# A change to a kernel

A Trainium2 kernel in raw Bass. Each change is traced through the code before it is run; then its result is given, and at the end why.

## The inputs

From the reference program:

~~~python
kernel_name = 'mk_early_fusion_d1_tok_img1024_r4_623484'
~~~

The reference program's inputs, by name, type and shape:

~~~text
x: float32 [64, 3, 96, 96]
txt: float32 [64, 32, 256]
L0_tok_W_lin: float32 [256, 768]
L0_tok_b_lin: float32 [256]
L0_tok_class_token: float32 [1, 1, 256]
L0_tok_position_embeddings: float32 [1, 37, 256]
L0_attn_w_qkv: float32 [256, 768]
L0_attn_w_out: float32 [256, 256]
L0_attn_b_out: float32 [256]
L0_ffn_norm1_w: float32 [256]
L0_ffn_Wq: float32 [256, 256]
L0_ffn_Wk: float32 [256, 64]
L0_ffn_Wv: float32 [256, 64]
L0_ffn_Wo: float32 [256, 256]
L0_ffn_norm2_w: float32 [256]
L0_ffn_router_w: float32 [256, 8]
L0_ffn_router_b: float32 [8]
L0_ffn_W1: float32 [8, 256, 1024]
L0_ffn_b1: float32 [8, 1024]
L0_ffn_W2: float32 [8, 256, 1024]
L0_ffn_b2: float32 [8, 1024]
L0_ffn_W3: float32 [8, 1024, 256]
L0_ffn_b3: float32 [8, 256]
~~~

## The kernel

This version passes the check below. Parts that the changes do not touch are left out, as marked.

~~~python
import numpy as np
import concourse.bass as bass
from concourse import mybir
from contextlib import ExitStack, contextmanager
F32 = mybir.dt.float32
BF16 = mybir.dt.bfloat16
U32 = mybir.dt.uint32
F32R = mybir.dt.float32r
ALU = mybir.AluOpType
ACT = mybir.ActivationFunctionType
AX = mybir.AxisListType
B = 64
D = 256
KC = D // 128
# ... lines 15 to 19 left out
SP_ = SEQ + 1
ROWS = B * SP_
NT = ROWS // 128
# ... lines 23 to 29 left out
E = 8
FF = 1024
FC = FF // 128
WP = FC
W3P = 4
EARLY = 3
R = 256
SIX = 6
MT = 7 * SIX
FULL = MT // SIX * (SIX - 1)
HALF = MT // SIX
EXTRA = 3
NGRP = B // 2
TM = 64
TR = SP_ - TM
CW = G * TM
RW = G * SP_
# ... lines 47 to 57 stand in the diff
def pairs(eng, lo, hi):
    with eng.Fori(0, (hi - lo) // 2) as p:
# ... lines 60 to 74 left out
        self.eng, self.sem, self.per_tile, self.n = eng, sem, per_tile, per_tile
# ... lines 76 to 83 left out
EMB = (0, 17, 16, 1, 18) + tuple(range(2, 16))
# ... lines 85 to 105 left out
PAIRS = tuple(range(15)) + (None,) + tuple(range(15, 26)) + (None,) + tuple(range(26, NGRP)) + (None,)
TAILS = tuple(c for c, g in enumerate(PAIRS) if g is None)
def tail_rows(c):
    lo = TAILS.index(c) * 128
    cuts = sorted({lo, lo + 128, -(-lo // TR) * TR, (lo + 128) // TR * TR})
    return [(r - lo, q - lo, r // TR, -(-q // TR), r % TR, q - (q - 1) // TR * TR) for r, q in zip(cuts, cuts[1:])]
def hu_loads(c):
    return 2 if PAIRS[c] is not None else len(tail_rows(c))
def hu_loaded(c):
# ... lines 115 to 120 stand in the diff
            n1w, wq, wk, wv, wo, n2w, n2c, rw, rb, w1, b1, w2, b2, w3, b3, route_h, expert_h, out):
    ctx = ExitStack()
# ... lines 123 to 127 left out
    xs_d = dram("xs_d", [XROWS, XC])
# ... lines 129 to 132 left out
    with ctx:
        def sb(name, shape, dt=F32):
            return ctx.enter_context(nc.sbuf_tensor(name, shape, dt))
# ... lines 136 to 144 left out
        def sem(name):
            return ctx.enter_context(nc.semaphore(name))
        bank = [ctx.enter_context(nc.psum_tensor(f"bank{i}", [128, 512], F32)) for i in range(8)]
# ... lines 148 to 163 left out
        ident = sb("ident", [128, 128])
# ... lines 165 to 178 left out
        wo_sb = sb("wo_sb", [128, KC, D])
        n2w_sb = sb("n2w_sb", [128, D])
        rw_sb = sb("rw_sb", [128, KC, E])
        rwn_sb = sb("rwn_sb", [128, KC, E])
# ... lines 183 to 190 left out
        ones_b = sb("ones_b", [128, 128], BF16)
        expc = sb("expc", [128, E + 72 + 48 + 6 + E + ZR + NT])
        rev = E + 72 + 48 + 6
        pad_rows, row_numbers = rev + E, rev + E + ZR
        zero = sb("zero", [128, ZR, XC])
# ... lines 196 to 201 left out
        s_zeroed = sem("s_zeroed")
# ... lines 203 to 258 left out
        og = [carve(region_b, 128, 2, D // 2) for s in range(4)]
# ... lines 260 to 265 left out
        b_xt, b_rope, b_qa, b_qb, b_ea, b_kb, b_eb, b_s, b_p, b_e, b_t, b_pt, b_pv, b_on = (
# ... lines 267 to 269 left out
        r_s, r_mx, r_p, r_e, r_t, r_pt, r_pv, r_rc, r_on = (
            sem(n) for n in ("r_s", "r_mx", "r_p", "r_e", "r_t", "r_pt", "r_pv", "r_rc", "r_on"))
        r_st = sem("r_st")
        region_c = [mem, 0]
        at = [carve(region_c, 128, 2 * D) for s in range(2)]
        sq = carve(region_c, 128, D)
        hur = [carve(region_c, 128, 2 * D) for s in range(2)]
        resc = [carve(region_c, 128, D) for s in range(2)]
        ac = carve(region_c, 128, D)
        region_c[1] = KC * 2 * FF
        img = carve(region_c, 128, RING, 2, XC)
        ms = sb("ms", [128, NT])
        mse = sb("mse", [128, NT])
        rms = sb("rms", [128, NT])
        c_in = sem("c_in")
        c_hu = [sem(f"c_hu{s}") for s in range(2)]
# ... lines 286 to 291 stand in the diff
        oh = sb("oh", [128, 2, NT, E])
        eq = sb("eq", [128, NT, E])
        om_b = sb("om_b", [128, NT, E], BF16)
        acc_f = sb("acc_f", [128, E])
        acc_b = sb("acc_b", [128, E], BF16)
# ... lines 297 to 302 left out
        g_om, g_pre, g_td, g_ex, g_sl, g_idx, g_meta, g_acc, g_tot, g_ms, g_r = (
            sem(n) for n in ("g_om", "g_pre", "g_td", "g_ex", "g_sl", "g_idx", "g_meta", "g_acc", "g_tot", "g_ms",
                             "g_r"))
        count = sb("count", [128, E])
        cmp = sb("cmp", [128, 2, E, 36])
        ntile = sb("ntile", [128, 2, E])
        single = sb("single", [1, E])
        tend = sb("tend", [1, 2, E])
        jump = sb("jump", [1, E])
        ecmp = sb("ecmp", [1, FULL + EXTRA, E])
        erow_f = sb("erow_f", [1, FULL + EXTRA])
        eidx = sb("eidx", [1, FULL + EXTRA])
# ... lines 315 to 317 left out
        hval = sb("hval", [1, 2, HALF, E + 2 * EXTRA])
        hsum = sb("hsum", [1, 2, HALF])
        eighth = sb("eighth", [1, 4])
# ... lines 321 to 329 stand in the diff
        b2s = [carve(region_m, 128, FC) for s in range(2)]
        b3s = [carve(region_m, 128, D) for s in range(2)]
# ... lines 332 to 354 left out
        def stored(eng, sems, lo, hi, each=1):
# ... lines 356 to 365 left out
        def _(sp):
            def load_a(n):
# ... lines 368 to 373 stand in the diff
                for h in range(2):
                    sp.dma_start(us_w[:, 2 * j + 34 * h:2 * j + 34 * h + 2, :], usl[s][h * B:(h + 1) * B])\
# ... lines 376 to 379 left out
            for dst, src in FIRST[:2]:
                sp.dma_start(dst, src).then_inc(s_first, 16)
# ... lines 382 to 388 left out
            for dst, src in CONSTS:
                sp.dma_start(dst, src).then_inc(s_const, 16)
# ... lines 391 to 394 left out
            for j in range(WT):
# ... lines 396 to 398 left out
                    store_l(j - 4)
                if j == 4:
# ... lines 401 to 412 stand in the diff
                store_l(j)
            sp.wait_ge(l_st[0], 32 * (WT // 2 + 1))
            sp.wait_ge(l_st[1], 32 * (WT // 2))
            sp.wait_ge(l_sl, 32)
            def load_b(g, s):
                need(sp, b_xt, g - 1)
                sp.dma_start(xg[s][:], us_v[:, bass.ds(2 * g, 2), :]).then_inc(b_in[s], 16)
            def store_r(r):
                sp.wait_ge(r_on, r + 1)
                for n in range(4):
                    dst = ar_d[(4 * r + n) * TR:(4 * r + n + 1) * TR, :].rearrange("t (j c) -> j t c", j=4)
                    sp.dma_start(dst, og_r[32 * n:32 * n + 4 * TR, :]).then_inc(r_st, 16)
            def load_hu(c):
                s, g = c % 2, PAIRS[c]
                need(sp, c_res, c - 1)
                if g is not None:
                    for m in range(2):
                        sp.dma_start(hur[s][m * TM:(m + 1) * TM, :], hu_w[2 * g + m, 0:TM, :]).then_inc(c_hu[s], 16)
                else:
                    for lo, hi, b0, b1_, t0, t1 in tail_rows(c):
                        sp.dma_start(hur[s][lo:hi, :], hu_w[b0:b1_, TM + t0:TM + t1, :]).then_inc(c_hu[s], 16)
            def load_tail(c):
                n = TAILS.index(c)
                sp.wait_ge(r_st, 64 * quads_before(c))
                if n:
                    sp.wait_ge(c_tr, TAILS[n - 1] + 1)
                sp.dma_start(ac, ar_d[n * 128:(n + 1) * 128, :]).then_inc(c_in, 16)
# ... lines 440 to 446 left out
            sp.wait_ge(l_hu[1], 32 * (WT // 2))
            load_b(2, 0)
# ... lines 449 to 470 stand in the diff
                return sp.value_load(eidx_f[0:1, bass.ds(j, 1)], min_val=0, max_val=E - 1)
            def load_w12(j, s):
                ex = expert(j)
                for n, w in enumerate((w1, w2)):
                    sp.dma_start(w12[s][:, n * KC:(n + 1) * KC, :],
                                 w[bass.ds(ex, 1), :, :].rearrange("o (c p) f -> (o p) c f", p=128))\
                      .then_inc(m_w12[s], 16)
            def load_x(j, s, rows):
                ex = expert(j)
                at = sp.value_load(row_f[0:1, bass.ds(j, 1)], min_val=0, max_val=XROWS - R)
                sp.dma_start(xm[s][:, 0:rows // 128, :],
                             xs_d[bass.ds(at, rows), :].rearrange("(m p) n -> p m n", p=128)).then_inc(m_x[s], 16)
                sp.dma_start(b1s[s][:], b1[bass.ds(ex, 1), :, :].rearrange("o p c -> (o p) c")).then_inc(m_w[s], 16)
                sp.dma_start(b2s[s][:], b2[bass.ds(ex, 1), :, :].rearrange("o p c -> (o p) c")).then_inc(m_w[s], 16)
# ... lines 485 to 492 left out
            def load_m(j, s, rows):
                sp.wait_ge(m_hT, FC * (j - 1))
                sp.wait_ge(m_meta, j - 1)
                apart(sp)
# ... lines 497 to 506 stand in the diff
                j, s = slot(p, k)
                if isinstance(j, int) and j < 2:
# ... lines 509 to 515 left out
            for s in range(2):
                sp.wait_ge(o_st[s], sent_before(HALF, 0, s))
        @block.tensor
        def _(pe):
# ... lines 520 to 523 left out
            def transposes(dst, src):
                for c in range(KC):
                    last = pe.transpose(dst[:, c * 128:(c + 1) * 128], src[:, c * 128:(c + 1) * 128], ident[:])
                return last
            def embed(n):
                s = n % 2
                ps = psE[embed_bank(n)]
# ... lines 531 to 534 left out
                pe.matmul(ps, erow[s][:, 0:128], erow[s][:, 128:], start=False, stop=True).then_inc(a_emb, 1)
# ... lines 536 to 604 left out
            psA, psB, psX = bank[0], bank[1], bank[0]
# ... lines 606 to 620 left out
            def taken(c):
                if c == 0:
                    pe.wait_ge(c_h2, 1)
                elif c > 0:
                    pe.wait_ge(c_b1, c)
# ... lines 626 to 638 left out
            def scores(g, s, u):
# ... lines 640 to 647 left out
                ps = psS[u % 2][:, 0:CW]
# ... lines 649 to 696 left out
            def c_turns(c):
                pe.wait_ge(b_pt, min(4 * (c + 2) + 1, 4 * NGRP))
                need(pe, c_ev, c)
                if c < NT and PAIRS[c] is not None:
                    g = PAIRS[c]
                    pe.wait_ge(b_on, 2 * (g + 1))
                    turned = psP[:, 0:D].rearrange("p (h m t) -> p h m t", h=2, m=2)
                    for m in range(2):
                        last = pe.transpose(turned[:, :, m, :], og[g % 4][:, m, :], ident[:])
                elif c < NT:
                    pe.wait_ge(c_in, 16 * (TAILS.index(c) + 1))
                    last = transposes(psP[:, 0:D], ac)
                if c:
# ... lines 710 to 719 stand in the diff
                if n:
                    pe.wait_ge(g_acc, n)
                    last = pe.matmul(dst.rearrange("p (t e) -> p t e", e=E), ones_b[:],
                                     acc_b[:].unsqueeze(1).to_broadcast([128, size, E]),
                                     start=False, stop=(size == 1), skip_group_check=True)
                for t in range(size - 1):
                    rest = size - 1 - t
                    last = pe.matmul(dst[:, (t + 1) * E:].rearrange("p (t e) -> p t e", e=E), ones_b[:],
                                     om_b[:, lo + t:lo + t + 1, :].to_broadcast([128, rest, E]),
                                     start=False, stop=(rest == 1), skip_group_check=True)
                return last
            def c_products(c):
                pe.wait_ge(c_ev, c + 1)
                taken(c - 1)
                if c < NT:
                    for k in range(KC):
                        last = pe.matmul(psB[:, 0:D], at[c % 2][:, k * 128:(k + 1) * 128], wo_sb[:, k, :],
                                         start=(k == 0), stop=(k == KC - 1))
                if c:
# ... lines 739 to 747 stand in the diff
                if n > 1:
# ... lines 749 to 787 left out
            project_a(0)
# ... lines 789 to 801 stand in the diff
            psH = [bank[2 + k] for k in range(4)]
            psY = [bank[6], bank[7]]
# ... lines 804 to 818 left out
            def m_up(p, q):
# ... lines 820 to 822 left out
                for k in range(FC):
                    pe.wait_ge(m_wlo, WP * j + k + 1)
# ... lines 825 to 853 left out
        def _(act):
            psT = [bank[2][:, 0:D], bank[3][:, 0:D]]
            psE = [bank[0][:, 0:D], bank[1][:, 0:D]]
            def h0_out(n):
                act.wait_ge(a_emb, n + 1)
                e, ps = EMB[n], psE[embed_bank(n)]
# ... lines 860 to 886 left out
            def a_turned(*pair):
                act.wait_ge(a_tr, pair[-1] + 1)
                need(act, a_mm, pair[0])
                turned = bank[2][:, :].rearrange("p (s n) -> p s n", s=2)
                half_ = slice(0, 2) if len(pair) == 2 else slice(pair[0] % 2, pair[0] % 2 + 1)
                act.copy(xnT[:, half_, :], turned[:, half_, :]).then_inc(a_xnT, len(pair))
            def qkv_out(a):
                s, i = a % 2, tile_of(a)
                ps = bank[4 + 2 * s]
# ... lines 896 to 969 left out
            psA, psB, psP, psR = bank[0], bank[1], bank[6], bank[7]
# ... lines 971 to 1000 left out
            def tail_exp(r):
                act.wait_ge(r_p, r + 1)
                p = p_r[:].rearrange("p g k -> p (g k)")
                act.activation(p, p, ACT.Exp, scale=float(HD) ** -0.5).then_inc(r_e, 1)
            def tail_pT(r):
                act.wait_ge(r_t, r + 1)
                need(act, r_pv, r)
                act.copy(pT_r[:].rearrange("p g q -> p (g q)"), psR[0:SP_, :]).then_inc(r_pt, 1)
            def c_out(c):
                act.wait_ge(c_tr, c + 1)
                need(act, c_mm, c - 1)
                if c == 0:
                    act.wait_ge(l_hu[0], 32 * (WT // 2 + 1))
                    act.wait_ge(l_hu[1], 32 * (WT // 2))
                cols = slice(0 if c < NT else D, 2 * D if c else D)
                act.copy(at[c % 2][:, cols], psP[:, cols]).then_inc(c_ev, 1)
            def c_copy(i):
                act.wait_ge(c_x2, i + 1)
                act.copy(img[:, ring(i), 1, 0:D], img[:, ring(i), 0, 0:D]).then_inc(c_img, 1)
            def c_square(i):
                act.wait_ge(c_h2, i + 1)
                need(act, c_sq, i)
                act.activation(sq[:], img[:, ring(i), 0, 0:D], ACT.Square, scale=float(D) ** -0.5,
                               accum_out=ms[:, i:i + 1])\
                   .then_inc(c_sq, 1)
            def weights(n):
                lo, hi = GROUPS[n]
                act.wait_ge(g_td, n + 1)
                act.activation(tdiff[:, lo:hi], tdiff[:, lo:hi], ACT.Exp).then_inc(g_ex, 1)
            def numbers(n):
                lo, hi = GROUPS[n]
                act.wait_ge(g_sl, n + 1)
                act.copy(slot_u[:, :, lo:hi], slot_f[:, :, lo:hi]).then_inc(g_idx, 1)
# ... lines 1034 to 1047 stand in the diff
                c_after(g - 3)
                b_exp(g, 2)
                if n < NGRP - 1:
# ... lines 1051 to 1069 left out
            evac_a(0, 0)
            evac_b(0, 0, 0)
# ... lines 1072 to 1083 stand in the diff
            psM = [bank[0], bank[1]]
            def m_silu(p, q, k):
                j, s = slot(p, q)
                rows = rows_in(q)
# ... lines 1088 to 1093 left out
            def m_hhigh(p, q, k):
# ... lines 1095 to 1098 left out
                act.copy(hTh[:, k, 0:rows], hT[k % 2][:, 0:rows]).then_inc(m_hh, 1)
            def m_in(p, q):
                j, s = slot(p, q)
                act.wait_ge(m_tr, j + 1)
                high, turned = (a.rearrange("p (c r) -> p c r", c=KC)[:, :, 0:rows_in(q)] for a in (xmh, psM[s][:, :]))
                act.copy(high, turned).then_inc(m_xh, 1)
            def w12_high(j, s, p):
                if p == 0:
                    act.wait_ge(m_w12[s], (j - s) * 16 + 32)
                cols = slice(p * FF // WP, (p + 1) * FF // WP)
                act.copy(w12h[s][:, :, cols], w12[s][:, :, cols]).then_inc(m_whi, 1)
            def w3_high(j, s, p):
# ... lines 1111 to 1113 left out
                act.copy(w3h[s][:, rows, :], w3s[s][:, rows, :]).then_inc(m_w3hi, 1)
            def m_out(p, q):
                j, s = slot(p, q)
                act.wait_ge(m_yo, j + 1)
                act.wait_ge(m_meta, j + 1)
# ... lines 1119 to 1127 stand in the diff
                after = (p, q + 1) if q + 1 < SIX else (p + 1, 0)
                for k in range(FC):
# ... lines 1130 to 1146 left out
        def _(pool):
            nc.gpsimd.memset(half[:], -0.5)
            nc.gpsimd.memset(kv[0:B, 0:2, :], 0.0).then_inc(s_ring, 1)
            nc.gpsimd.memset(zero[:], 0.0).then_inc(s_zero, 1)
# ... lines 1151 to 1178 left out
            def w_weights(j):
# ... lines 1180 to 1187 left out
                dst = w6[j % 2]
                g.tensor_copy(dst[:, :, 0:2], ew[:, 0, :, 0:2])
                g.tensor_copy(dst[:, :, 4:6], ew[:, 1, :, 2:4])
                g.tensor_tensor(dst[:, :, 2:4], ew[:, 0, :, 2:4], ew[:, 1, :, 0:2], ALU.add).then_inc(w_wt, 1)
            for j in range(WT + 3):
                if j == 0:
                    pool.wait_ge(s_const, 16 * len(CONSTS))
                    nc.gpsimd.tensor_copy(zero[:, :, XC - 1], expc[:, pad_rows:pad_rows + ZR]).then_inc(s_fill, 1)
# ... lines 1196 to 1199 left out
                if j == 2:
                    l_scale(LAST)
# ... lines 1202 to 1208 stand in the diff
                nc.gpsimd.tensor_scalar(mse[:, lo:hi], ms[:, lo:hi], 1e-6, None, ALU.add).then_inc(g_ms, 1)
                pool.wait_ge(g_ms, n + 1)
                nc.gpsimd.tensor_tensor(rms[:, lo:hi], mse[:, lo:hi], half[:, 0:1].to_broadcast([128, hi - lo]),
                                        ALU.pow).then_inc(g_r, 1)
            scale(0)
            for n, (lo, hi) in enumerate(GROUPS):
# ... lines 1215 to 1228 stand in the diff
                j, s = slot(p, k)
                parts = rows_in(k) // 128
# ... lines 1231 to 1237 left out
            def m_add(p, k):
# ... lines 1239 to 1243 left out
                for m in range(rows_in(k) // 128):
                    nc.gpsimd.indirect_dma_start(
                        out=out_f[:, :], out_offset=bass.IndirectOffsetOnAxis(ap=idm[s][m][:], axis=0),
                        in_=ym[s][:, m], in_offset=None, compute_op=ALU.add).then_inc(o_st[s], 16)
# ... lines 1248 to 1256 left out
        def _(dve):
# ... lines 1258 to 1367 left out
            def b_rotate(g, s):
# ... lines 1369 to 1371 left out
                for n, (dst, tab) in enumerate(((ra, rope_e), (rb_, rope_o))):
                    src = psX[:, n * 2 * SP_:(n + 1) * 2 * SP_].rearrange("p (m t) -> p m t", m=2)
# ... lines 1374 to 1402 left out
            def tail_sub(r):
                dve.wait_ge(r_mx, r + 1)
                need(dve, r_t, r)
                v.tensor_tensor(p_r[:], tail_s, pmax_r[:].unsqueeze(2).to_broadcast([128, G, SP_]),
                                ALU.subtract).then_inc(r_p, 1)
            def tail_norm(r):
# ... lines 1409 to 1419 left out
                last.then_inc(r_on, 1)
            def b_keys(g, s):
# ... lines 1422 to 1425 left out
                v.tensor_tensor(kbd[s][:], keys, own_rows, ALU.mult).then_inc(b_kb, 1)
            psB = bank[1]
            cd = Chain(dve, d_ch, 200)
            cd.tile(0)
            def c_take(c):
                dve.wait_ge(c_mm, c + 1)
                if c < NT:
                    dve.wait_ge(c_hu[c % 2], hu_loaded(c))
# ... lines 1434 to 1436 left out
                    if c >= RING:
                        for n, (lo, hi) in enumerate(GROUPS):
                            if lo <= c - RING < hi:
# ... lines 1440 to 1448 stand in the diff
                s = i % 2
                dve.wait_ge(c_h2, i + 1)
                need(dve, c_st[s], 16 * (i // 2))
# ... lines 1452 to 1476 stand in the diff
                if k == 0:
                    cd(v.scalar_tensor_tensor(lg[:, lo:hi, :], oh[:, 0, lo:hi, :], -3.0e38, lg[:, lo:hi, :],
                                              ALU.mult, ALU.add))
                else:
                    v.tensor_tensor(om_b[:, lo:hi, :], oh[:, 0, lo:hi, :], oh[:, 1, lo:hi, :], ALU.add)\
# ... lines 1482 to 1494 stand in the diff
                cd(v.tensor_tensor(oh[:, :, lo:hi, :], oh[:, :, lo:hi, :],
                                   slotv[:, lo:hi, :].unsqueeze(1).to_broadcast([128, 2, hi - lo, E]), ALU.mult))
                v.tensor_reduce(slot_f[:, :, lo:hi], oh[:, :, lo:hi, :], AX.X, ALU.add).then_inc(g_sl, 1)
# ... lines 1498 to 1508 stand in the diff
            def weigh(n):
                lo, hi = GROUPS[n]
                at = slice(ring(lo), ring(lo) + hi - lo)
                dve.wait_ge(g_ex, n + 1)
                cd(v.tensor_scalar(wsum[:, lo:hi], tdiff[:, lo:hi], 1.0, None, ALU.add))
                cd(v.reciprocal(w0[:, lo:hi], wsum[:, lo:hi]))
                v.tensor_copy(img[:, at, 0, D], w0[:, lo:hi])
                v.tensor_tensor(img[:, at, 1, D], w0[:, lo:hi], tdiff[:, lo:hi], ALU.mult)
# ... lines 1517 to 1538 stand in the diff
                    b_max(g - 1, 2)
                    b_sub(g - 1, 1)
# ... lines 1541 to 1563 left out
                if n >= 3:
                    c_step(n - 3)
# ... lines 1566 to 1602 stand in the diff
            cd(v.scalar_tensor_tensor(cand[:, 0, 0:E], pairs_e, float(R), expc[0:1, 0:E], ALU.mult, ALU.add))
            v.tensor_copy(cand[:, 1, 0:E], place_no[:, 0:E])
            cd(v.tensor_tensor(cand[:, 2, 0:E], tend[:, 1, :], single[:], ALU.subtract))
            cd(v.tensor_scalar(first_free[:], place_no[:, 0:FULL], total_p, None, ALU.is_equal))
            cd(v.tensor_scalar(eighth[:, 0:1], total_s, float(E), None, ALU.is_equal))
            cd(v.tensor_scalar(eighth[:, 1:2], cand[:, 0, E - 1:E], -float(E * CAP), None, ALU.add))
            cd(v.tensor_tensor(eighth[:, 2:3], eighth[:, 0:1], eighth[:, 1:2], ALU.mult))
# ... lines 1610 to 1616 stand in the diff
            v.scalar_tensor_tensor(over_row, half_no, float(R // 2), erow_f[:, FULL:].unsqueeze(2).to_broadcast(extra),
                                   ALU.mult, ALU.add)
            v.tensor_copy(over_ex, eidx[:, FULL:].unsqueeze(2).to_broadcast(extra))
# ... lines 1620 to 1634 left out
            v.tensor_copy(eidx_u[:, :, SIX - 1], hsum[:, 1, :]).then_inc(d_exp, 1)
# ... lines 1636 to 1638 left out
            def w12_rest(j, s, p):
                dve.wait_ge(m_whi, WP * j + p + 1)
                low, whole, high = (w[s][:, :, p * FF // WP:(p + 1) * FF // WP] for w in (w12l, w12, w12h))
                rest(low, whole, high).then_inc(m_wlo, 1)
# ... lines 1643 to 1646 left out
            def m_in(p, q):
                j, s = slot(p, q)
                dve.wait_ge(m_xh, j + 1)
                low, turned, high = (a.rearrange("p (c r) -> p c r", c=KC)[:, :, 0:rows_in(q)]
                                     for a in (xml, psM[s][:, :], xmh))
                rest(low, turned, high).then_inc(m_xT, 1)
            def m_hidden(p, q, k):
# ... lines 1654 to 1657 left out
                v.scalar_tensor_tensor(hT[k % 2][:, 0:rows], bank[2 + k % 4][:, R:R + rows], b2s[s][:, k:k + 1],
                                       sil[k % 2][:, 0:rows], ALU.add, ALU.mult).then_inc(m_hT, 1)
# ... lines 1660 to 1663 left out
            def m_yout(p, q):
# ... lines 1665 to 1667 left out
                dve.wait_ge(m_b3[s], (j - s) * 8 + 16)
# ... lines 1669 to 1677 stand in the diff
                after = (p, q + 1) if q + 1 < SIX else (p + 1, 0)
# ... lines 1679 to 1776 left out
~~~

## The check

Each version is built for the chip and then run in the instruction-level simulator with its race detector on. The run must end, and the outputs must be finite and agree with the reference within bounds. A version can fail by a data race, a semaphore race, a deadlock, NaN or inf, wrong values, a read of memory that it has not written, or a refusal by the build. The simulator fills memory that was never written with NaN and refuses most reads of bytes that still belong to an earlier tile.

## Change 1, to the kernel above

~~~diff
--- before.py
+++ after.py
@@ -47,11 +47,12 @@
 VW = HD + 1
 MASK = -1.0e9
 ZR = 7
-GROUPS = ((0, 8), (8, 17), (17, 26), (26, 31), (31, 35))
+GROUPS = ((0, 8), (8, 17), (17, 26), (26, 30), (30, 34), (34, 35))
 RING = 26
 CAP = ROWS + R
 SPARE = 7
 XROWS = E * CAP + SPARE * R
+FILLS = XROWS // (128 * ZR)
 XC = D + 2
 PAD = 128 * ZR
 @contextmanager
@@ -115,6 +116,13 @@
     return 16 * sum(hu_loads(n) for n in range(c % 2, c + 1, 2))
 def quads_before(c):
     return min(NGRP // 2, -(-(TAILS.index(c) + 1) * 128 // (4 * TR)))
+def choose_at(n, part):
+    return GROUPS[n][1] + 1 + part
+def norm_at(i):
+    lo, hi = [g for g in GROUPS if g[0] <= i < g[1]][0]
+    return hi + 1 + (i - lo if hi < 26 else (i - lo) // 2)
+def place_at(n):
+    return GROUPS[n][1] + 5
 def ring(i):
     return i % RING
 def program(nc, xp, emb, txt, w_lin, w_qkv, w_out, b_out, cnt, ident_h, mask_h, rope_h,
@@ -286,6 +294,7 @@
         c_tr, c_ev, c_mm, c_h2, c_b1, c_sq, c_x2, c_img, c_res = (
             sem(n) for n in ("c_tr", "c_ev", "c_mm", "c_h2", "c_b1", "c_sq", "c_x2", "c_img", "c_res"))
         c_st = [sem(f"c_st{s}") for s in range(2)]
+        z_tr, z_ev, z_mm, z_rt, z_pl = (sem(n) for n in ("z_tr", "z_ev", "z_mm", "z_rt", "z_pl"))
         lg = sb("lg", [128, NT, E])
         topv = sb("topv", [128, NT, 2])
         topi = sb("topi", [128, NT, 2])
@@ -321,9 +330,7 @@
         first_free = sb("first_free", [1, FULL])
         eidx_u = sb("eidx_u", [1, HALF, SIX], U32)
         row_u = sb("row_u", [1, HALF, SIX], U32)
-        spare_u = sb("spare_u", [1, E], U32)
-        d_exp, d_pad, d_ch = sem("d_exp"), sem("d_pad"), sem("d_ch")
-        s_pad = sem("s_pad")
+        d_exp, d_slot, d_ch = sem("d_exp"), sem("d_slot"), sem("d_ch")
         s_out = [sem(f"s_out{n}") for n in range(len(GROUPS))]
         region_m = [mem, m_cols]
         b1s = [carve(region_m, 128, FC) for s in range(2)]
@@ -368,6 +375,11 @@
                 need(sp, a_emb, n - 1)
                 sp.dma_start(xin[n % 2][:], xp[EMB[n]]).then_inc(a_xin[n % 2], 16)
                 sp.dma_start(erow[n % 2][:], emb[EMB[n]]).then_inc(a_xin[n % 2], 16)
+            def fill(n):
+                lo = n * 128 * ZR
+                k = min(ZR, (XROWS - lo) // 128)
+                sp.dma_start(xs_d[lo:lo + 128 * k, :].rearrange("(p r) n -> p r n", p=128), zero[:, 0:k, :])\
+                  .then_inc(s_zeroed, 16)
             def store_l(j):
                 s = j % 2
                 sp.wait_ge(l_u, norm_of(2 * j + 1) + 1)
@@ -401,12 +413,12 @@
                     sp.wait_ge(l_u, norm_of(LAST) + 1)
                     sp.dma_start(us_d[LAST * 128:, :], hh).then_inc(l_sl, 16)
                     sp.dma_start(hu_d[LAST * 128:, :], hu[:, LAST].rearrange("p k n -> p (k n)")).then_inc(l_sl, 16)
+                if j == 1:
                     sp.wait_ge(s_fill, 1)
-                    for n in range(SPARE * R // 128 // ZR):
-                        lo = E * CAP + n * ZR * 128
-                        sp.dma_start(xs_d[lo:lo + ZR * 128, :].rearrange("(p r) n -> p r n", p=128),
-                                     zero[:]).then_inc(s_zeroed, 16)
-                if j == 12:
+                if 3 <= j < 15:
+                    for n in range(3):
+                        fill(3 * (j - 3) + n)
+                if j == 15:
                     sp.dma_start(out_f[ROWS:, :].rearrange("(p r) n -> p r n", p=128), zero[:, :, 0:D])\
                       .then_inc(s_zeroed, 16)
             for j in range(WT - 4, WT):
@@ -449,22 +461,22 @@
             for n in range(NT):
                 if n + 3 < NGRP:
                     load_b(n + 3, (n + 3) % 2)
+                if n == NGRP:
+                    store_r(NGRP // 2 - 1)
                 load_hu(n)
+                if 2 * n + 36 <= FILLS:
+                    for k in range(2 * n + 36, min(2 * n + 38, FILLS + 1)):
+                        fill(k)
+                if n == NT - 2:
+                    load_tail(TAILS[-1])
                 if n >= 2:
                     store_c(n - 2)
                 if n in TAILS[:-1]:
                     load_tail(n)
-                if n % 2 == 0 and 0 < n <= NGRP:
+                if n % 2 == 0 and 0 < n < NGRP:
                     store_r(n // 2 - 1)
-                if n == NGRP:
-                    load_tail(TAILS[-1])
             store_c(NT - 2)
             store_c(NT - 1)
-            sp.wait_ge(d_pad, 1)
-            for e in range(E):
-                at = sp.value_load(spare_u[0:1, e:e + 1], min_val=0, max_val=E * CAP - R)
-                sp.dma_start(xs_d[bass.ds(at, R), :].rearrange("(p r) n -> p r n", p=128), zero[:, 0:R // 128, :])\
-                  .then_inc(s_pad, 16)
             sp.wait_ge(c_res, NT)
             eidx_f, row_f = (t[:].rearrange("p a b -> p (a b)") for t in (eidx_u, row_u))
             def expert(j):
@@ -497,10 +509,10 @@
                 load_x(j, s, rows)
                 load_w12(j, s)
                 load_down(j, s)
+            sp.wait_ge(d_slot, 1)
+            load_w12(0, 0)
             sp.wait_ge(d_exp, 1)
-            load_w12(0, 0)
-            sp.wait_ge(s_zeroed, 16 * (1 + SPARE * R // 128 // ZR))
-            sp.wait_ge(s_pad, 16 * E)
+            sp.wait_ge(s_zeroed, 16 * (2 + FILLS))
             for n, (lo, hi) in enumerate(GROUPS):
                 sp.wait_ge(s_out[n], 32 * (hi - lo))
             def load_slot(p, k):
@@ -710,10 +722,10 @@
                     pe.wait_ge(c_h2, c)
                     last = transposes(psP[:, D:2 * D], img[:, ring(c - 1), 0, 0:D])
                 last.then_inc(c_tr, 1)
-            def places(n):
+            def places(n, ps):
                 lo, hi = GROUPS[n]
                 size = hi - lo
-                dst = psB[:, 288:288 + size * E]
+                dst = ps[:, 288:288 + size * E]
                 pe.wait_ge(g_om, n + 1)
                 last = pe.matmul(dst, tri_b[:], om_b[:, lo:hi, :].rearrange("p t e -> p (t e)"),
                                  start=True, stop=(n == 0 and size == 1), skip_group_check=True)
@@ -739,9 +751,9 @@
                     for k in range(KC):
                         last = pe.matmul(psB[:, D:D + E], at[c % 2][:, D + k * 128:D + (k + 1) * 128], rwn_sb[:, k, :],
                                          start=(k == 0), stop=(k == KC - 1))
-                for n, (lo, hi) in enumerate(GROUPS[:-1]):
-                    if c == hi + 2:
-                        last = places(n)
+                for n in range(len(GROUPS) - 3):
+                    if c == place_at(n):
+                        last = places(n, psB)
                 last.then_inc(c_mm, 1)
             def b_group(g):
                 s, n, even, r, c = g % 2, g, g % 2 == 0, g // 2, g - 3
@@ -789,13 +801,61 @@
             project_b(0)
             for g in range(NGRP + 2):
                 b_group(g)
-            for c in range(NGRP - 1, NT + 1):
-                c_turns(c)
-                c_products(c)
-            taken(NT)
-            places(len(GROUPS) - 1).then_inc(g_pre, 1)
+            def z_turn(i, dst):
+                g = PAIRS[i]
+                if g is not None:
+                    pe.wait_ge(b_on, 2 * (g + 1))
+                    turned = dst.rearrange("p (h m t) -> p h m t", h=2, m=2)
+                    for m in range(2):
+                        last = pe.transpose(turned[:, :, m, :], og[g % 4][:, m, :], ident[:])
+                    return last
+                pe.wait_ge(c_in, 16 * (TAILS.index(i) + 1))
+                return transposes(dst, ac)
+            def z_back(i, dst):
+                pe.wait_ge(c_h2, i + 1)
+                return transposes(dst, img[:, ring(i), 0, 0:D])
+            def z_project(dst, src):
+                for k in range(KC):
+                    last = pe.matmul(dst, src[:, k * 128:(k + 1) * 128], wo_sb[:, k, :], start=(k == 0), stop=(k == KC - 1))
+                return last
+            def z_route(dst, src):
+                for k in range(KC):
+                    last = pe.matmul(dst, src[:, k * 128:(k + 1) * 128], rwn_sb[:, k, :], start=(k == 0),
+                                     stop=(k == KC - 1))
+                return last
+            pe.wait_ge(r_on, NGRP // 2)
+            pe.wait_ge(c_ev, NT - 4)
+            z_turn(31, bank[2][:, 0:D])
+            z_turn(32, bank[2][:, D:2 * D]).then_inc(z_tr, 1)
+            z_turn(33, bank[3][:, 0:D])
+            z_back(30, bank[3][:, D:2 * D]).then_inc(z_tr, 1)
+            taken(NT - 5)
+            pe.wait_ge(z_ev, 1)
+            z_project(bank[4][:, 0:D], at[0][:, 0:D]).then_inc(z_mm, 1)
+            z_project(bank[5][:, 0:D], at[0][:, D:2 * D]).then_inc(z_mm, 1)
+            pe.wait_ge(z_ev, 2)
+            z_project(bank[0][:, 0:D], at[1][:, 0:D]).then_inc(z_mm, 1)
+            z_route(bank[0][:, 256:256 + E], at[1][:, D:2 * D]).then_inc(z_rt, 1)
+            places(3, psB).then_inc(g_pre, 1)
+            z_back(31, bank[6][:, 0:D])
+            z_back(32, bank[6][:, D:2 * D]).then_inc(z_tr, 1)
+            z_back(33, bank[7][:, 0:D]).then_inc(z_tr, 1)
+            pe.wait_ge(z_ev, 3)
+            z_route(bank[3][:, 0:E], at[0][:, 0:D])
+            z_route(bank[3][:, E:2 * E], at[0][:, D:2 * D])
+            pe.wait_ge(z_ev, 4)
+            z_route(bank[3][:, 2 * E:3 * E], at[1][:, 0:D]).then_inc(z_rt, 1)
+            z_turn(34, bank[2][:, 0:D]).then_inc(z_tr, 1)
+            pe.wait_ge(z_ev, 5)
+            z_project(bank[4][:, 0:D], at[0][:, 0:D]).then_inc(z_mm, 1)
+            z_back(34, bank[6][:, 0:D]).then_inc(z_tr, 1)
+            pe.wait_ge(z_ev, 6)
+            z_route(bank[5][:, 0:E], at[1][:, 0:D]).then_inc(z_rt, 1)
+            pe.wait_ge(z_pl, 1)
+            places(4, psB).then_inc(g_pre, 1)
+            places(5, bank[7]).then_inc(g_pre, 1)
             pe.wait_ge(g_acc, len(GROUPS))
-            pe.matmul(psB[:, 480:480 + E], ones_b[:], acc_b[:], start=True, stop=True).then_inc(g_tot, 1)
+            pe.matmul(bank[0][:, 480:480 + E], ones_b[:], acc_b[:], start=True, stop=True).then_inc(g_tot, 1)
             pe.wait_ge(g_sl, len(GROUPS))
             pe.wait_ge(d_exp, 1)
             psM = [bank[0], bank[1]]
@@ -1034,14 +1094,14 @@
             def c_after(c):
                 if 0 <= c < NT:
                     c_square(c)
-                for n, (lo, hi) in enumerate(GROUPS[:-1]):
-                    if c == hi + 1:
+                for n in range(len(GROUPS) - 3):
+                    if c == choose_at(n, 3):
                         weights(n)
-                    if c == hi + 2:
+                    if c == place_at(n):
                         numbers(n)
-                    for i in range(lo, hi):
-                        if c == hi + 1 + (i - lo) // 2:
-                            c_copy(i)
+                for i in range(26):
+                    if c == norm_at(i):
+                        c_copy(i)
             def b_group(g):
                 s, n, odd, r = g % 2, g, g % 2 == 1, g // 2
                 b_exp(g, 1)
@@ -1072,12 +1132,37 @@
             b_exp(0, 0)
             for g in range(NGRP):
                 b_group(g)
-            for g in range(NGRP, NT + 3):
-                c_after(g - 3)
-                c_out(g - 2)
-            weights(len(GROUPS) - 1)
-            numbers(len(GROUPS) - 1)
-            for i in range(*GROUPS[-1]):
+            c_after(NGRP - 3)
+            c_out(NGRP - 2)
+            c_after(NGRP - 2)
+            def z_copy(n, banks, dst):
+                act.wait_ge(z_tr, n)
+                act.copy(dst, banks).then_inc(z_ev, 1)
+            act.wait_ge(c_mm, NT - 4)
+            z_copy(1, bank[2][:, :], at[0][:, :])
+            z_copy(2, bank[3][:, :], at[1][:, :])
+            weights(3)
+            c_square(31)
+            c_square(32)
+            act.wait_ge(z_mm, 2)
+            z_copy(3, bank[6][:, :], at[0][:, :])
+            c_square(33)
+            act.wait_ge(z_mm, 3)
+            z_copy(4, bank[7][:, 0:D], at[1][:, 0:D])
+            numbers(3)
+            act.wait_ge(z_rt, 2)
+            z_copy(5, bank[2][:, 0:D], at[0][:, 0:D])
+            for i in range(*GROUPS[3]):
+                c_copy(i)
+            c_square(34)
+            z_copy(6, bank[6][:, 0:D], at[1][:, 0:D])
+            weights(4)
+            numbers(4)
+            for i in range(*GROUPS[4]):
+                c_copy(i)
+            weights(5)
+            numbers(5)
+            for i in range(*GROUPS[5]):
                 c_copy(i)
             for n in range(len(GROUPS) - 1):
                 act.wait_ge(s_out[n], 32 * (GROUPS[n][1] - GROUPS[n][0]))
@@ -1119,9 +1204,11 @@
                 for m in range(rows_in(q) // 128):
                     last = act.mul(ym[s][:, m], ym[s][:, m], wm[s][:, m:m + 1])
                 last.then_inc(m_sc, 1)
-            for p in range(WP):
+            for p in range(EARLY):
                 w12_high(0, 0, p)
             m_in(0, 0)
+            for p in range(EARLY, WP):
+                w12_high(0, 0, p)
             def m_slot(p, q):
                 j, s = slot(p, q)
                 last = isinstance(j, int) and j == MT - 1
@@ -1202,7 +1289,7 @@
                 if j >= 3:
                     l_scale(2 * (j - 3))
                     l_scale(2 * (j - 3) + 1)
-            pool.wait_ge(s_zeroed, 16 * (1 + SPARE * R // 128 // ZR))
+            pool.wait_ge(s_zeroed, 16 * (2 + FILLS))
             def scale(n):
                 lo, hi = GROUPS[n]
                 pool.wait_ge(c_sq, hi)
@@ -1215,14 +1302,14 @@
                 pool.wait_ge(g_meta, n + 1)
                 pool.wait_ge(g_idx, n + 1)
                 for i in range(lo, hi):
-                    if n == len(GROUPS) - 2 and i == hi - 2:
+                    if n in (3, 4) and i == lo:
                         scale(n + 1)
                     pool.wait_ge(c_img, i + 1)
                     for k in range(2):
                         nc.gpsimd.indirect_dma_start(
                             out=xs_d[:, :], out_offset=bass.IndirectOffsetOnAxis(ap=slot_u[:, k, i:i + 1], axis=0),
                             in_=img[:, ring(i), k, :], in_offset=None).then_inc(s_out[n], 16)
-                if n < len(GROUPS) - 2:
+                if n < 3:
                     scale(n + 1)
             stored(pool, c_st, 0, NT)
             def m_rows(p, k):
@@ -1440,9 +1527,9 @@
                                 dve.wait_ge(s_out[n], 32 * (hi - lo))
                     v.tensor_tensor(img[:, ring(c), 0, 0:D], psB[:, 0:D], hur[c % 2][:, D:2 * D], ALU.add)\
                      .then_inc(c_h2, 1)
-                for n, (lo, hi) in enumerate(GROUPS[:-1]):
-                    if c == hi + 2:
-                        place_in(n)
+                for n in range(len(GROUPS) - 3):
+                    if c == place_at(n):
+                        place_in(n, psB)
                 if c:
                     v.tensor_copy(lg[:, c - 1, :], psB[:, D:D + E]).then_inc(c_b1, 1)
             def c_result(i):
@@ -1452,25 +1539,32 @@
                 v.tensor_tensor(resc[s][:], img[:, ring(i), 0, 0:D], hur[s][:, 0:D], ALU.add).then_inc(c_res, 1)
             def c_norm(i):
                 dve.wait_ge(g_r, [lo <= i < hi for lo, hi in GROUPS].index(True) + 1)
-                dve.wait_ge(c_tr, i + 2)
+                if i < 30:
+                    dve.wait_ge(c_tr, i + 2)
+                else:
+                    dve.wait_ge(z_tr, {30: 2, 31: 3, 32: 3, 33: 4, 34: 6}[i])
                 dve.wait_ge(c_res, i + 1)
                 dve.wait_ge(c_sq, i + 1)
                 v.scalar_tensor_tensor(img[:, ring(i), 0, 0:D], img[:, ring(i), 0, 0:D], rms[:, i:i + 1], n2w_sb[:],
                                        ALU.mult, ALU.mult).then_inc(c_x2, 1)
-            def choose(n, k):
+            def choose(n, part):
                 lo, hi = GROUPS[n]
+                k = part // 2
                 shape = [128, hi - lo, E]
                 reverse = expc[:, rev:rev + E].unsqueeze(1).to_broadcast(shape)
-                if k == 0:
-                    dve.wait_ge(c_b1, hi)
+                if part == 0:
+                    dve.wait_ge(c_b1, min(hi, NT - 5))
                     dve.wait_ge(g_r, n + 1)
-                    cd(v.tensor_tensor(lg[:, lo:hi, :], lg[:, lo:hi, :], rms[:, lo:hi].unsqueeze(2).to_broadcast(shape), ALU.mult))
+                    cd(v.tensor_tensor(lg[:, lo:hi, :], lg[:, lo:hi, :], rms[:, lo:hi].unsqueeze(2).to_broadcast(shape),
+                                       ALU.mult))
                     cd(v.tensor_tensor(lg[:, lo:hi, :], lg[:, lo:hi, :], rb_sb[:].unsqueeze(1).to_broadcast(shape),
                                        ALU.add))
-                cd(v.tensor_reduce(topv[:, lo:hi, k], lg[:, lo:hi, :], AX.X, ALU.max))
-                cd(v.tensor_tensor(eq[:, lo:hi, :], lg[:, lo:hi, :],
-                                   topv[:, lo:hi, k].unsqueeze(2).to_broadcast(shape), ALU.is_equal))
-                cd(v.tensor_tensor(eq[:, lo:hi, :], eq[:, lo:hi, :], reverse, ALU.mult))
+                if part % 2 == 0:
+                    cd(v.tensor_reduce(topv[:, lo:hi, k], lg[:, lo:hi, :], AX.X, ALU.max))
+                    cd(v.tensor_tensor(eq[:, lo:hi, :], lg[:, lo:hi, :],
+                                       topv[:, lo:hi, k].unsqueeze(2).to_broadcast(shape), ALU.is_equal))
+                    cd(v.tensor_tensor(eq[:, lo:hi, :], eq[:, lo:hi, :], reverse, ALU.mult))
+                    return
                 cd(v.tensor_reduce(topi[:, lo:hi, k], eq[:, lo:hi, :], AX.X, ALU.max))
                 cd(v.tensor_tensor(oh[:, k, lo:hi, :], reverse,
                                    topi[:, lo:hi, k].unsqueeze(2).to_broadcast(shape), ALU.is_equal))
@@ -1482,13 +1576,16 @@
                      .then_inc(g_om, 1)
                     v.tensor_tensor(tdiff[:, lo:hi], topv[:, lo:hi, 1], topv[:, lo:hi, 0], ALU.subtract)\
                      .then_inc(g_td, 1)
-            def place_in(n):
+            def choose_all(n):
+                for part in range(4):
+                    choose(n, part)
+            def place_in(n, ps):
                 lo, hi = GROUPS[n]
                 shape = [128, hi - lo, E]
-                if n == len(GROUPS) - 1:
-                    dve.wait_ge(g_pre, 1)
+                if n >= 3:
+                    dve.wait_ge(g_pre, n - 2)
                 cd(v.tensor_tensor(slotv[:, lo:hi, :],
-                                   psB[:, 288:288 + (hi - lo) * E].rearrange("p (t e) -> p t e", e=E),
+                                   ps[:, 288:288 + (hi - lo) * E].rearrange("p (t e) -> p t e", e=E),
                                    expc[:, 0:E].unsqueeze(1).to_broadcast(shape), ALU.add))
             def place(n):
                 lo, hi = GROUPS[n]
@@ -1498,11 +1595,12 @@
             def total(n):
                 lo, hi = GROUPS[n]
                 dve.wait_ge(g_om, n + 1)
-                dve.wait_ge(c_mm, hi + 3 if n < len(GROUPS) - 1 else NT + 1)
+                if n < 3:
+                    dve.wait_ge(c_mm, place_at(n) + 1)
+                else:
+                    dve.wait_ge(g_pre, n - 2)
                 dst = acc_f if n else count
                 cd(v.tensor_reduce(dst[:], om_b[:, lo:hi, :].rearrange("p t e -> p e t"), AX.X, ALU.add))
-                if n == len(GROUPS) - 1:
-                    dve.wait_ge(g_pre, 1)
                 if n:
                     cd(v.tensor_tensor(count[:], count[:], acc_f[:], ALU.add))
                 v.tensor_copy(acc_b[:], count[:]).then_inc(g_acc, 1)
@@ -1517,22 +1615,24 @@
                 rows = expc[:, row_numbers + lo:row_numbers + hi]
                 v.tensor_copy(img[:, at, 0, D + 1], rows)
                 v.tensor_copy(img[:, at, 1, D + 1], rows).then_inc(g_meta, 1)
+            def c_before(c):
+                for n in range(len(GROUPS) - 3):
+                    for part in range(4):
+                        if c == choose_at(n, part):
+                            choose(n, part)
+                    if c == place_at(n) + 1:
+                        weigh(n)
+                for i in range(26):
+                    if c == norm_at(i):
+                        c_norm(i)
             def c_step(c):
+                c_before(c)
                 c_take(c)
-                if c < NT:
-                    c_result(c)
-                for n, (lo, hi) in enumerate(GROUPS[:-1]):
-                    if c == hi:
-                        choose(n, 0)
-                    if c == hi + 1:
-                        choose(n, 1)
-                    if c == hi + 2:
+                c_result(c)
+                for n in range(len(GROUPS) - 3):
+                    if c == place_at(n):
                         place(n)
                         total(n)
-                        weigh(n)
-                    for i in range(lo, hi):
-                        if c == hi + 1 + (i - lo) // 2:
-                            c_norm(i)
             def b_group(g):
                 s, n, even, r = g % 2, g, g % 2 == 0, g // 2
                 if 0 < n <= NGRP:
@@ -1566,37 +1666,66 @@
             b_rotate(0, 0)
             for g in range(NGRP + 2):
                 b_group(g)
-            for c in range(NGRP - 1, NT + 1):
-                c_step(c)
-            last = len(GROUPS) - 1
-            choose(last, 0)
-            choose(last, 1)
-            place_in(last)
-            place(last)
-            weigh(last)
-            for i in range(*GROUPS[last]):
+            def z_sum(i, ps, at_mm):
+                dve.wait_ge(z_mm, at_mm)
+                dve.wait_ge(c_hu[i % 2], hu_loaded(i))
+                for n, (lo, hi) in enumerate(GROUPS):
+                    if lo <= i - RING < hi:
+                        dve.wait_ge(s_out[n], 32 * (hi - lo))
+                v.tensor_tensor(img[:, ring(i), 0, 0:D], ps, hur[i % 2][:, D:2 * D], ALU.add).then_inc(c_h2, 1)
+                c_result(i)
+            choose_all(3)
+            z_sum(31, bank[4][:, 0:D], 1)
+            z_sum(32, bank[5][:, 0:D], 2)
+            z_sum(33, bank[0][:, 0:D], 3)
+            dve.wait_ge(z_rt, 1)
+            v.tensor_copy(lg[:, 30, :], bank[0][:, 256:256 + E])
+            place_in(3, psB)
+            dve.sem_inc(z_pl, 1)
+            place(3)
+            total(3)
+            weigh(3)
+            for i in range(*GROUPS[3]):
                 c_norm(i)
-            total(last)
+            dve.wait_ge(z_rt, 2)
+            cd(v.tensor_copy(lg[:, 31:34, :], bank[3][:, 0:3 * E].rearrange("p (t e) -> p t e", e=E)))
+            z_sum(34, bank[4][:, 0:D], 4)
+            choose_all(4)
+            place_in(4, psB)
+            place(4)
+            total(4)
+            weigh(4)
+            dve.wait_ge(z_rt, 3)
+            cd(v.tensor_copy(lg[:, 34, :], bank[5][:, 0:E]))
+            choose_all(5)
+            for i in range(*GROUPS[4]):
+                c_norm(i)
+            place_in(5, bank[7])
+            place(5)
+            total(5)
+            weigh(5)
+            c_norm(34)
             dve.wait_ge(g_tot, 1)
-            cd(v.tensor_copy(count[:], psB[:, 480:480 + E]))
-            v.tensor_tensor(spare_u[:], count[0:1, :], expc[0:1, 0:E], ALU.add).then_inc(d_pad, 1)
+            cd(v.tensor_copy(count[:], bank[0][:, 480:480 + E]))
             place_no = expc[0:1, E + 72:E + 72 + 48]
             cd(v.tensor_tensor(cmp[:], count[:].unsqueeze(1).unsqueeze(3).to_broadcast([128, 2, E, 36]),
                                expc[:, E:E + 72].rearrange("p (a i) -> p a i", a=2).unsqueeze(2)
                                .to_broadcast([128, 2, E, 36]), ALU.is_gt))
             cd(v.tensor_reduce(ntile[:], cmp[:], AX.X, ALU.add))
             pairs_e = ntile[0:1, 1, :]
-            cd(v.tensor_tensor(single[:], ntile[0:1, 0, :], pairs_e, ALU.subtract))
             ones = route_f[0:1, 128:128 + E]
             cd(v.tensor_tensor_scan(tend[:, 0, :], ones, pairs_e, 0.0, ALU.mult, ALU.add))
-            cd(v.tensor_tensor_scan(tend[:, 1, :], ones, single[:], 0.0, ALU.mult, ALU.add))
-            cd(v.tensor_scalar(jump[:], pairs_e, -float(R), float(CAP), ALU.mult, ALU.add))
-            total_p, total_s = tend[:, 0, E - 1:E], tend[:, 1, E - 1:E]
             shape = [1, FULL + EXTRA, E]
             cd(v.tensor_tensor(ecmp[:], place_no[:, 0:FULL + EXTRA].unsqueeze(2).to_broadcast(shape),
                                tend[:, 0, :].unsqueeze(1).to_broadcast(shape), ALU.is_ge))
             cd(v.tensor_reduce(eidx[:], ecmp[:], AX.X, ALU.add))
             cd(v.tensor_scalar(eidx[:], eidx[:], float(E - 1), None, ALU.min))
+            v.tensor_copy(eidx_u[:, :, 0:SIX - 1], eidx[:, 0:FULL].rearrange("p (a b) -> p a b", a=HALF))\
+             .then_inc(d_slot, 1)
+            cd(v.tensor_tensor(single[:], ntile[0:1, 0, :], pairs_e, ALU.subtract))
+            cd(v.tensor_tensor_scan(tend[:, 1, :], ones, single[:], 0.0, ALU.mult, ALU.add))
+            cd(v.tensor_scalar(jump[:], pairs_e, -float(R), float(CAP), ALU.mult, ALU.add))
+            total_p, total_s = tend[:, 0, E - 1:E], tend[:, 1, E - 1:E]
             cd(v.tensor_tensor(ecmp[:], ecmp[:], jump[:].unsqueeze(1).to_broadcast(shape), ALU.mult))
             cd(v.tensor_reduce(erow_f[:], ecmp[:], AX.X, ALU.add))
             cd(v.scalar_tensor_tensor(erow_f[:], place_no[:, 0:FULL + EXTRA], float(R), erow_f[:], ALU.mult, ALU.add))
@@ -1610,7 +1739,6 @@
             v.scalar_tensor_tensor(row_u[:, :, 0:SIX - 1], first_free[:].rearrange("p (a b) -> p a b", a=HALF),
                                    eighth[:, 2:3], erow_f[:, 0:FULL].rearrange("p (a b) -> p a b", a=HALF),
                                    ALU.mult, ALU.add)
-            v.tensor_copy(eidx_u[:, :, 0:SIX - 1], eidx[:, 0:FULL].rearrange("p (a b) -> p a b", a=HALF))
             extra = [1, EXTRA, 2]
             over_row, over_ex, over_at = (cand[:, n, E:].rearrange("p (a b) -> p a b", a=EXTRA) for n in range(3))
             half_no = place_no[:, 0:2].unsqueeze(1).to_broadcast(extra)
@@ -1669,9 +1797,11 @@
                 need(dve, o_st[s], sent_before(p, q, s))
                 v.tensor_tensor(ym[s][:, 0:parts], bank[6 + s][:, 0:parts * D].rearrange("p (m n) -> p m n", m=parts),
                                 b3s[s][:].unsqueeze(1).to_broadcast([128, parts, D]), ALU.add).then_inc(m_yo, 1)
-            for p in range(WP):
+            for p in range(EARLY):
                 w12_rest(0, 0, p)
             m_in(0, 0)
+            for p in range(EARLY, WP):
+                w12_rest(0, 0, p)
             def m_slot(p, q):
                 j, s = slot(p, q)
                 last = isinstance(j, int) and j == MT - 1
~~~

### Trace

1. The hunks in order.
- Constants: `GROUPS` gets six groups, (26,30), (30,34), (34,35) last; `FILLS`; new `choose_at`, `norm_at`, `place_at`.
- Semaphores: `z_tr, z_ev, z_mm, z_rt, z_pl`, `d_slot` added; `d_pad`, `s_pad` removed, as is the tensor `spare_u`.
- SP: `fill(n)` zeroes all of `xs_d` on `s_zeroed`; per-expert padding is removed; the `store_r`/`load_tail` order changes; slot 0's `load_w12` is issued on `d_slot`.
- PE: `places(n, ps)`; placing at `place_at(n)` for n < 3; the tail loop is replaced by z code on banks 0 and 2 to 7; `g_tot` moves to bank 0.
- ACT: `c_after` uses `choose_at`, `place_at`, `norm_at`; the tail loop is replaced; weight splits are reordered around `m_in`.
- Pool: the wait becomes 2 + FILLS, and `scale` is placed differently.
- DVE: `choose` is split in four parts, `c_before` runs before `c_take`, the tail is replaced by z code, and the `eidx_u` write moves earlier with `d_slot`.

2. Sizes. The old `GROUPS` end at 35, so NT = 35, ROWS = 4480 and SP_ = 70. `NGRP = B // 2` is 32. `PAIRS` has 15+1+11+1+6+1 = 35 entries, with `TAILS` = (15, 27, 34). `TR` is 6.

3. Do the fills match the waits? CAP = 4480+256 = 4736, and XROWS = 8*4736 + 7*256 = 39680. FILLS = 39680 // 896 = 44. Trips j = 3..14 issue fills 0..35. The later loop has `2 * n + 36 <= FILLS` for n = 0..4: k = 36,37; 38,39; 40,41; 42,43; and for n = 4 `min(44+..., 45)` gives only 44. That is 45 fills; fill(44) starts at row 39424 with k = min(7, 2) = 2 and ends at 39680. With the store to `out_f` the total is 46 = 2 + 44. Both waits ask 16*46, and Pool's wait precedes every scatter. The counts close.

4. Does removing the padding lose rows? The old code zeroed R rows after each expert's count, after the scatters had been issued. The new code zeroes every row before any scatter, since Pool waits for `s_zeroed`. The source rows `zero` are complete after `s_fill`, which is awaited at j = 1. No unwritten row is left.

5. How far do the main loops carry c? PE has `for g in range(NGRP + 2)` with `c = g - 3`, so c reaches 33 - 3 = 30. DVE has `c_step(n - 3)` with the same range, so its last call is c_step(30). The removed loops `for c in range(NGRP - 1, NT + 1)` began at 31, which agrees. The new waits agree too: `c_ev` NT-4 = 31, and `c_b1` capped at NT-5 = 30. ACT now ends with `c_after(29)`, `c_out(30)`, `c_after(30)`.

6. At which c do the group actions fall?
- Group 0 (hi 8): choose at 9..12, place at 13, weigh at 14, norms at 9..16.
- Group 1 (hi 17): choose at 18..21, place at 22, weigh at 23, norms at 18..26.
- Group 2 (hi 26): choose at 27, 28, 29, 30; `place_at(2)` = 26 + 5 = 31; weigh at 32; norm of i = 25 at 27 + 8//2 = 31.

Since no engine reaches 31, is group 2's placing emitted elsewhere?

7. Looking for it in the new tails. PE calls `places(3, psB)`, `places(4, psB)`, `places(5, bank[7])`, never places(2). DVE calls `place_in`, `place`, `total`, `weigh` for 3, 4 and 5 only, and `c_norm` for `GROUPS[3]`, `GROUPS[4]` and 34, never 25. ACT calls `numbers` for 3, 4, 5 and `c_copy` over groups 3 to 5, never numbers(2) or c_copy(25). The left-out parts of the `b_group` bodies are untouched, while `place_at` is a new name, so its uses are the printed ones. Group 2 is chosen but never placed, totalled or weighed.

8. Who waits on it? Pool, for n = 2, has `pool.wait_ge(g_meta, n + 1)` = 3 and `pool.wait_ge(g_idx, n + 1)` = 3. `g_meta` is incremented once per `weigh`; weigh(0) and weigh(1) make 2. `g_idx` is incremented once per `numbers`; before the tail it also stands at 2. Could the third increment come from group 3? DVE's tail starts with `choose_all(3)`, whose part 0 has `dve.wait_ge(g_r, n + 1)` = 4. `g_r` rises in Pool's `scale`: scale(0), scale(1), scale(2) give 3. scale(3) is issued only after the loop over group 2, by `if n < 3: scale(n + 1)`. Pool is held before that loop by `g_meta` at 3.

9. The cycle follows: Pool needs `g_meta` 3, which only a DVE `weigh` gives; the next one, weigh(3), stands behind choose_all(3); choose_all(3) needs `g_r` 4, which Pool gives behind its `g_meta` wait. ACT stops too: weights(3) waits for `g_td` 4, raised at the end of choose(3, 3).

10. A second stop lies behind it. `places(3)` has `pe.wait_ge(g_acc, n)` = 3, while totals 0 and 1 give 2; total(3) waits for `g_pre` 1, which follows places(3). Even with `g_r` supplied, PE and DVE would hold each other.

11. Remaining places, briefly. `z_sum(31)` reuses ring slot 5 and waits for `s_out[0]`, which is reachable. The plain copy into `lg[:, 30, :]` is followed by `cd` steps before choose(4); VectorE is a strict FIFO in the Trainium skill (PSUM page), and a `cd` step stands between. `dve.sem_inc(z_pl, 1)` comes after `place_in` through the chain; `Chain`'s body is left out. PE's `z_turn(31)` writes bank 2 after `r_on` 16 and `c_ev` 31, late in the attention work. None of these offers a certain earlier fault.

12. Weighing. The stop of steps 8 and 9 depends on loop bounds and counts alone, so it occurs on every schedule. The earlier path through c = 30 retains its waits for each placed group. The forecast is that Pool, DVE, ACT and PE end waiting, with group 2's placing never issued.

Verdict before the run: it deadlocks (chance of passing: 3 in 100).

### Result

The version deadlocked.

~~~text
DeadlockException: Deadlock detected!
simulate(): machine quiescent with 55 timeline(s) still parked — deadlock:
  core 0 I-16664: parked on SemWait { wait: SyncWait { sync_type: semaphore, id: 198, ant_name: Some("g_td"), wait_mode: sem_ge_imm, wait_value: Some(4), wait_reg: None }, receive_overhead_ns: 8 }
  core 0 I-20169: parked on SemWait { wait: SyncWait { sync_type: semaphore, id: 202, ant_name: Some("g_meta"), wait_mode: sem_ge_imm, wait_value: Some(3), wait_reg: None }, receive_overhead_ns: 8 }
  core 0 I-23750: parked on SemWait { wait: SyncWait { sync_type: semaphore, id: 206, ant_name: Some("g_r"), wait_mode: sem_ge_imm, wait_value: Some(4), wait_reg: None }, receive_overhead_ns: 7 }
[cut]
~~~

## Trying a fix

Steps 6 to 9 found it: Pool is parked on `g_meta` 3, DVE on `g_r` 4 and ACT on `g_td` 4. Place group 2 at c = 30, right after its last `choose`, and issue `weigh(2)`, `c_norm(25)` and `c_copy(25)` before group 3's choosing and weighting.

~~~diff
--- before.py
+++ after.py
@@ -123,5 +123,5 @@
     return hi + 1 + (i - lo if hi < 26 else (i - lo) // 2)
 def place_at(n):
-    return GROUPS[n][1] + 5
+    return GROUPS[n][1] + 4
 def ring(i):
     return i % RING
@@ -1136,4 +1136,5 @@
             c_out(NGRP - 2)
             c_after(NGRP - 2)
+            c_copy(25)
             def z_copy(n, banks, dst):
                 act.wait_ge(z_tr, n)
@@ -1675,4 +1676,5 @@
                 v.tensor_tensor(img[:, ring(i), 0, 0:D], ps, hur[i % 2][:, D:2 * D], ALU.add).then_inc(c_h2, 1)
                 c_result(i)
+            c_before(NGRP - 1)
             choose_all(3)
             z_sum(31, bank[4][:, 0:D], 1)
~~~

`c_before(30)` raises `g_om` before `c_take(30)`, so PE can place group 2; `total(2)` gives `g_acc` 3. `c_before(31)` issues exactly `weigh(2)` and `c_norm(25)`. Pool then gets `g_meta`, `g_idx` and `c_img` counts and runs `scale(3)`. Groups 0 and 1 also place one step earlier, with `weigh` still one step behind `weights`. The tail's later counts close on paper, but its banks and the earlier weight load never ran before, so a hidden race is the main risk. Chance of passing: 72 in 100.

The patched version failed with a data race.

~~~text
PsumBankConflict: PSUM bank conflict (core 0): DVE READ(bank0) and the earlier PE WRITE(bank0) both use PSUM bank 0, partitions 0-31, and nothing orders them: the earlier instruction is PE instruction #2429 and engine DVE is only synchronized with PE instructions through #2427. Two engines may not access one 2048-byte PSUM bank within the same 32-partition quadrant at the same time, reads included and whether or not their bytes overlap (here partitions 0-127 on PE and 0-127 on DVE): the bank is one single-ported RAM per partition and the hardware does not arbitrate. On trn2 the NEFF runs to completion and NRT reports TRAINIUM_NC_ERROR_TYPE_PSUM_COLLISION (NRT_EXEC_COMPLETED_WITH_ERR, code 1004), a colliding read can return corrupted data and a colliding Activation or DVE write is mostly dropped; measured for every pairing of a PE write, an Activation read or write and a DVE read or write in one block, clean across quadrants and across banks. Order the two with a semaphore wait, or put them on different banks. (neuron-cc's scheduler fences such pairs, in a pass concourse does not run;
~~~

### A second try, on top of the first

The first fault is gone: the run has passed group 2's placing, and another fault that the deadlock hid now shows. PE raises `z_mm` to 3 with the last matmul of `z_project(bank[0][:, 0:D], ...)`, then issues two `z_route` matmuls into columns 256 to 263 of the same bank. DVE's `z_sum(33, bank[0][:, 0:D], 3)` waits only for `z_mm` 3, so it is synchronized through PE instruction #2427 while #2429, the second routing matmul, may still write bank 0. Disjoint columns do not help; the rule goes by bank and quadrant. The wait for `z_rt` 1 stands one line too late. This repair puts it before `z_sum(33)`. Every other printed reader of a tail bank waits for the last PE write into it before PE's next guarded write.

~~~diff
--- before.py
+++ after.py
@@ -1680,6 +1680,6 @@
             z_sum(31, bank[4][:, 0:D], 1)
             z_sum(32, bank[5][:, 0:D], 2)
+            dve.wait_ge(z_rt, 1)
             z_sum(33, bank[0][:, 0:D], 3)
-            dve.wait_ge(z_rt, 1)
             v.tensor_copy(lg[:, 30, :], bank[0][:, 256:256 + E])
             place_in(3, psB)
~~~

With `z_rt` 1 awaited first, both routing matmuls are complete before DVE touches bank 0, and PE's next write there, the total, follows `g_acc` 6. PE reaches that increment on `z_ev` 2 and `z_mm` alone, neither of which needs `z_sum(33)`, so no cycle arises. Later tail steps, the earlier `load_w12(0, 0)` and the reordered splits have still not run; their printed counts and banks agree, which leaves a moderate risk. Chance of passing: 77 in 100.

The patched version passed the check.

The run ended and the outputs agreed, so the two added calls, the new `place_at` and the moved wait suffice together; the patched version was not run on a chip. The patch cures both faults and gives up DVE's sum beside the two routing matmuls. The first forecast's "its banks [...] never ran before" is false: ACT had passed `z_copy(2, ...)`, so banks 2 and 3 had run. The second's "on `z_ev` 2 and `z_mm` alone" is false: PE raises `z_mm` and also waits for `z_ev` 1, `c_h2` and more.

## Why change 1 failed

The rule comes from the code: each `wait_ge` needs its increments from emitted instructions that do not themselves stand behind that wait. Before the change, each group but the last was placed at hi + 2, and the tail loop `for c in range(NGRP - 1, NT + 1)` carried every index past the main loop, so nothing keyed to an index was lost. A chip would hang as well, since the instructions are absent from the program itself.

The second fault follows the Trainium skill's PSUM page: two engines may not touch one bank in the same 32-partition quadrant at once, whichever columns they use. An increment on the projection's last matmul says nothing of the routing matmuls issued after it. The old loop put `c_mm` on the last matmul of `c_products`, routing and placing included, and DVE waited for it before any read of `psB`. The tail split that one increment into `z_mm` and `z_rt`, while the projection of tile 33 and the routing of tile 30 shared bank 0. A chip could meet the collision too, as nothing in the program ordered the pair.

The trace in hindsight. The forecast was right. Steps 6 and 7 decided it: `place_at(2)` = 31 against a last c of 30, then no group 2 call in either tail. Steps 8 and 9 name exactly the three semaphores printed, with the values 3, 4 and 4.

One side remark is unsupported: step 4 says the old padding came after the scatters had been issued, but no printed wait puts the last group's scatters before `d_pad`. The verdict does not rest on it. Step 1 gives the z code banks 0 and 2 to 7; its `places` calls on `psB` use bank 1 as well.

Step 10's second stop is real in the failing code, but the first stop comes earlier. The patched version lacks it, as `total(2)` runs at c = 30. Step 11 went through the remaining places and missed the race on bank 0, which the first try's run showed: `z_sum(33, ...)` waited for `z_mm` alone. Step 7 took the left-out `b_group` bodies as untouched, and step 11 rested on the left-out `Chain` body; the patched version's run, race detector on, reported nothing at `lg[:, 30, :]` or `z_pl`.

To carry over. When a software pipeline's work is keyed to a step index and its drain loop is replaced by hand-written tail code, compute the largest index each engine reaches and list every group's actions that fall beyond it. Bring each such action within the loop's reach or issue it in the tail, ahead of what needs it; otherwise a wait on its semaphore may never end. Where the tail also splits one increment into several, check that each access to a PSUM bank is ordered, before or after, against every access of another engine to the same bank and 32-partition quadrant, reads included, not just against the writes to the columns it uses.
